# A change to a kernel

A Trainium2 kernel in raw Bass. Each change is traced through the code before it is run; then its result is given, and at the end why.

## The inputs

From the reference program:

~~~python
kernel_name = 'mk_perceiver_d2_seqx_r4_950e23'
~~~

The reference program's inputs, by name, type and shape:

~~~text
x: float32 [8, 64, 512]
ctx_512: float32 [8, 1601, 128]
L0_xattn_Wq: float32 [512, 512]
L0_xattn_Wkv_expand: float32 [1024, 128]
L0_xattn_Wout: float32 [512, 512]
L0_attn_w_qkv: float32 [512, 1536]
L0_attn_w_proj: float32 [512, 512]
L0_ffn_Wg: float32 [2, 512, 8]
L0_ffn_bg: float32 [2, 8]
L0_ffn_Wup: float32 [6, 512, 256]
L0_ffn_bup: float32 [6, 256]
L0_ffn_Wsw: float32 [6, 256, 256]
L0_ffn_bsw: float32 [6, 256]
L0_ffn_Wdn: float32 [6, 256, 512]
L0_ffn_bdn: float32 [6, 512]
L0_ffn_Wsu: float32 [512, 512]
L0_ffn_bsu: float32 [512]
L0_ffn_Wsa: float32 [256, 256]
L0_ffn_bsa: float32 [256]
L0_ffn_Wsd: float32 [512, 512]
L0_ffn_bsd: float32 [512]
L1_xattn_Wq: float32 [2048, 512]
L1_xattn_w_kc_q: float32 [16, 128, 384]
L1_xattn_w_kc_kv: float32 [16, 128, 128]
L1_xattn_W_qr: float32 [16, 384, 64]
L1_xattn_W_kr: float32 [16, 128, 64]
L1_xattn_Wo: float32 [512, 2048]
L1_attn_W_in: float32 [4384, 512]
L1_attn_conv_w: float32 [2304, 4]
L1_attn_conv_b: float32 [2304]
L1_attn_dt_bias: float32 [32]
L1_attn_A_log: float32 [32]
L1_attn_D_param: float32 [32]
L1_attn_norm_w: float32 [2048]
L1_attn_W_out: float32 [512, 2048]
L1_ffn_gate_w: float32 [512, 8]
L1_ffn_Wg: float32 [8, 512, 256]
L1_ffn_Wu: float32 [8, 512, 256]
L1_ffn_Wd: float32 [8, 256, 512]
L1_ffn_A: float32 [8, 512, 16]
L1_ffn_B: float32 [8, 16, 512]
~~~

## The kernel

This version passes the check below. Parts that the changes do not touch are left out, as marked.

~~~python
from contextlib import ExitStack
import numpy as np
import concourse.bass as bass
from concourse import mybir
F32 = mybir.dt.float32
F32R = mybir.dt.float32r
BF16 = mybir.dt.bfloat16
ALU = mybir.AluOpType
ACT = mybir.ActivationFunctionType
AX_X = mybir.AxisListType.X
P = 128
B, S, H = 8, 64, 512
T = B * S
# ... lines 14 to 22 left out
XH, XQ, XR = 16, 384, 64
QT = XQ // P
# ... lines 25 to 58 left out
CONSTANTS, CONSTANT_COLS = offsets([
    ("ident", P), ("mean", P), ("rope", P), ("causal", S), ("upto", S), ("after", P),
    ("cos_b", S), ("sin_b", S), ("cos_q", QT * S), ("sin_q", QT * S),
# ... lines 62 to 70 left out
def shape_constants():
# ... lines 72 to 96 left out
    tiles = lambda a: a.reshape(QT, P, S).transpose(1, 0, 2)
    own = query_order()
    by_source = np.concatenate([own[P:2 * P], own[:P], own[2 * P:]])
    put("cos_q", tiles(np.cos(fq)[own]))
# ... lines 101 to 113 left out
def lay_out(i):
# ... lines 115 to 167 left out
    to_rotary = i["L1_xattn_W_qr"][:, own, :].reshape(XH, QT, P, XR).transpose(0, 2, 1, 3).reshape(XH, P, QT * XR)
# ... lines 169 to 238 left out
def perceiver_stack(nc, x_in, ctx_first, ctx_in, weights, small_in, constants_in, rope_k_in, rotary_in_dram, x_out):
    starts = plan_starts()
    last_stage = LAST_STAGE
    with ExitStack() as held:
        def sb(name, shape, dt=F32, scope=None):
            return (scope or held).enter_context(nc.sbuf_tensor(name, shape, dt))
        def sem(name):
            return held.enter_context(nc.semaphore(name))
# ... lines 247 to 256 left out
        psum = held.enter_context(nc.psum_tensor("psum", [P, 8, 512], F32))
        def bank(k):
            return psum[:, k, :]
        def by_batch(ap):
            return ap.rearrange("p (b s) -> p b s", s=S)
# ... lines 262 to 293 left out
        with ExitStack() as scope:
# ... lines 295 to 297 left out
            logit_p = psum[:, 4, 0:32].rearrange("p (g e) -> p g e", g=G)
            gate_p = psum[:, 4, 32:288].rearrange("p (a g e) -> p a g e", a=8, g=G)
            sum_p = psum[:, 4, 288:292].rearrange("p (g o) -> p g o", g=G)
            pairs_p = psum[:, 5, :].rearrange("p (a g e j) -> p a g e j", a=2, g=G, e=NE)
# ... lines 302 to 317 left out
        with ExitStack() as scope:
            hk_pair = sb("hk_pair", [P, 2, 2, T], F32R, scope)
            by_sin, shift, rotary_q = xc, xc[:, QT, :], rstd
            turned = sb("turned", [P, 2, QT, T], F32, scope)
            rotary_w = sb("rotary_w", [P, ROTARY_HEADS, QT * XR + P], F32, scope)
# ... lines 323 to 398 left out
        q_halves_moved, q_rotary, q_rotary_in = sem("q_halves_moved"), sem("q_rotary"), sem("q_rotary_in")
# ... lines 400 to 402 left out
        q_by_cos, q_by_sin, q_rotated = sem("q_by_cos"), sem("q_by_sin"), sem("q_rotated")
# ... lines 404 to 537 left out
        def _(pool):
# ... lines 539 to 549 left out
            def context_steps(b, buffer, reused):
# ... lines 551 to 562 left out
                pool.tensor_tensor(kv[:, early, :], kv[:, early, :], kv_turn[:, early, :], ALU.add).then_inc(kv_half, 1)
                if reused:
                    pool.wait_ge(qu_low, 4 * b - 2)
                pool.tensor_tensor(kv[:, late, :], kv[:, late, :], kv_turn[:, late, :], ALU.add).then_inc(kv_step, 1)
# ... lines 567 to 589 left out
            def first_context_steps():
                half = CD // 2
                pool.wait_ge(ctx_loaded, 16)
                for a, tiles in enumerate((slice(0, 7), slice(7, KT))):
# ... lines 594 to 602 left out
                    pool.tensor_tensor(kv[:, tiles, :], kv[:, tiles, :], kv_turn[:, tiles, :], ALU.add
# ... lines 604 to 726 left out
        def pair_bank(h):
            return 1 if h % 2 == 0 else 5
# ... lines 729 to 746 left out
        def _(pe):
# ... lines 748 to 986 left out
            def two_tiles(n, slot, act, first_bank, signal, kts=FT):
                chunk_ready(n)
                wide(slot, 0, act, bank(first_bank), kts).then_inc(signal, 1)
                wide(slot, kts, act, bank(first_bank + 1), kts).then_inc(chunk_used, 1)
# ... lines 991 to 1051 left out
                    if norm is not None and m == FT - 1:
                        means(norm, (0, 1))
                    for k in range(2):
                        mm = product(bank(4 + m), quarter_tile(n + m // 2, 2 * (m % 2) + k),
                                     lambda part, k=k: mid_pairs[:, e % 2, part, k, :],
                                     stop=e == NE - 1 and k == 1)
                    if m % 2:
                        mm.then_inc(chunk_used, 1)
                    elif e == NE - 1:
                        mm.then_inc(mixed_out, 1)
            if runs("C"):
                layer_norm(2, 2)
            for p in range(2 if runs("C") else 0):
                if p:
                    second_opening()
                else:
                    n = up_chunk(0, 0, 0)
                    pe.wait_ge(setup, 10)
                    chunk_ready(n)
                    chunk_ready(n + 1)
                    normal_tiles(2, [(bank(0), lambda f: quarter_tile(n, f), chunk_used),
                                     (bank(1), lambda f: quarter_tile(n + 1, f), chunk_used),
                                     (bank(4)[0:NE, :], gate_tile(0), logits)])
                up_tile(p, 1, 0)
                turn_logits(p)
                if p:
                    up_tile(p, 1, 1)
                    second_products(p, 0)
                    up_tile(p, 2, 0)
                    turn_rows(p)
                    up_tile(p, 2, 1)
                    pe.wait_ge(hid_high, 2 * (NE + 1) + 2)
                else:
                    second_products(p, 0)
                    up_tile(p, 1, 1)
                    turn_rows(p)
                    pe.wait_ge(hid_high, 2 + 1)
                    up_tile(p, 2, 0)
                pe.wait_ge(rows_in, p + 1)
                for e in range(4):
                    spread_row(e, C_SPREAD_BANKS[e])
                second_products(p, 1)
                if p == 0:
                    up_tile(p, 2, 1)
                for m in (0, 3, 1, 2):
                    pe.wait_ge(spread_in, SPREAD_0[p] + (3, 5, 6, 4)[m])
                    pe.matmul(bank(4 + m), bias_r[:, m * P:(m + 1) * P], w_rows[:, :], start=True, stop=False)
                down_products(p, 0)
                for e in range(2, NE):
                    second_products(p, e)
                    if e < NE - 1:
                        up_tiles(p, e + 1)
                    down_products(p, e - 1)
                down_products(p, NE - 1, 3 if p else None)
            if runs("D"):
                layer_norm(3, 2)
                def head_states(h):
                    n = DB + 2 * h - 1
                    chunk_ready(n)
                    pe.wait_ge(hk_low, h)
                    wide(n % 2, 0, xn, bank(0)).then_inc(chunk_used, 1)
                def turn_keys(b, part, k_bank):
                    if isinstance(b, int) and b == 0:
                        pe.wait_ge(kv_step, 3)
                    elif part == 0:
                        pe.wait_ge(kv_half, b)
                    elif part == 2:
                        pe.wait_ge(kv_step, 3 * b + 3)
                    for k in range(*KEY_TILES[part]):
                        rows = P if k < KT - 1 else LASTK
                        at = (k - KEY_TILES[part][0]) * P
                        mm = pe.transpose(bank(k_bank)[:, at:at + rows], kv[0:rows, k, :],
                                          constant("ident", rows)[:, 0:rows])
                    mm.then_inc(keys_t, 1)
                def first_keys(part):
                    pe.wait_ge(keys_high, part) if part else pe.wait_ge(hk_low, XH)
                    turn_keys(0, part, KEYS_BANK)
                def head_queries(h):
                    n = query_chunk(h)
                    chunk_ready(n)
# ... lines 1132 to 1140 stand in the diff
                            first_keys(1)
                        if k == 1:
                            mm.then_inc(q_big, 1)
                            if h == XH - 1:
                                first_keys(2)
                    mm.then_inc(chunk_used, 1)
                def rotary_queries(h, k_bank=4):
                    slot = h % ROTARY_HEADS
                    if h in (0, 2, ROTARY_HEADS):
                        pe.wait_ge(rotary_loaded[(0, 2, ROTARY_HEADS).index(h)], 16)
                    if h:
                        pe.wait_ge(q_rotary_in, h)
                    pe.wait_ge(q_rotated, QT * h + QT)
                    for side in range(2):
                        pe.matmul(bank(k_bank)[side * XR:(side + 1) * XR, :], rotary_w[:, slot, side * XR:(side + 1) * XR],
                                  turned[:, h % 2, side, :], start=True, stop=False)
                    for side in range(2):
                        mm = pe.matmul(bank(k_bank)[side * XR:(side + 1) * XR, HALVES[side]],
                                       rotary_w[:, slot, 2 * XR:3 * XR], turned[:, h % 2, 2, HALVES[side]],
                                       start=False, stop=True)
                    mm.then_inc(q_rotary, 1)
                def latent_queries(h, k_bank=7):
                    pe.wait_ge(q_rotary_in, h + 1)
                    if h:
                        pe.wait_ge(q_lat_in, h + 1)
                    pe.matmul(bank(k_bank), rotary_w[:, h % ROTARY_HEADS, QT * XR:QT * XR + P], rotary_q[:, :],
                              start=True, stop=True).then_inc(q_lat, 1)
                for n in (DB, DB + 1):
                    chunk_ready(n)
                normal_tiles(3, [(bank(0), slot_tile(DB % 2, 0), chunk_used)],
                             [(bank(6), slot_tile((DB + 1) % 2, 0), chunk_used)])
                for h in range(XH):
                    head_queries(h)
                    if h == XH - 2:
                        first_keys(0)
                    if h == XH - 1:
                        first_keys(3)
                    if h:
                        rotary_queries(h - 1)
                    if h < XH - 2:
                        head_states(h + 2)
                    if h:
                        latent_queries(h - 1)
                def score_row(i, k, r, chunks=range(4)):
                    unit, buffer, keys = 8 * i + k, k % 2, (k // 4) % 2
                    if r == 0:
                        pe.wait_ge(qu_low, unit + 1)
                        if k % 4 == 0:
                            pe.wait_ge(keys_low, 4 * (2 * i + k // 4) + 4)
                    banks = row_banks(unit, r)
                    for c in chunks:
                        if isinstance(unit, int) and (unit, r) == (1, 0):
                            pe.wait_ge(exp_done, 6 if c < 3 else 9)
                        elif banks == (0, 1, 2, 3):
                            pe.wait_ge(exp_done, 6 * unit + 3 * r + (1, 1, 2, 3)[c])
                        elif r == 0 and c == 3:
                            pe.wait_ge(q_rotary_in, XH - 1)
                        elif r == 1 and c == 2:
                            pe.wait_ge(q_rotary_in, XH)
                        elif r == 1 and c == 3:
                            pe.wait_ge(q_lat_in, XH + 1)
                        product(bank(banks[c])[:, 0:402],
                                lambda part: q_pair[:, buffer, part, r * P:(r + 1) * P],
                                lambda part, c=c: kv_t[:, keys, part, 400 * c:400 * c + 402],
                                start=True, stop=True).then_inc(scored, 1)
                def turn_exp(i, k, q, k_bank):
                    if q == 0:
                        pe.wait_ge(exp_done, 6 * (8 * i + k) + 9)
                    for t in range(2 * q, min(2 * q + 2, KT)):
                        rows = P if t < KT - 1 else LASTK
                        for r in range(2):
                            at = (t % 2) * 256 + r * P
                            mm = pe.transpose(bank(k_bank)[0:rows, at:at + P],
                                              expo[:, k % 2, r, t * P:t * P + rows], constant("ident"))
                    mm.then_inc(exp_t, 1)
                def add_values(i, k, q):
                    unit, buffer = 8 * i + k, (k // 4) % 2
                    if q == 0:
                        if k % 4 == 0:
                            pe.wait_ge(values_split, 2 * i + k // 4 + 1)
                        pe.wait_ge(inverted, unit + 1)
                        pe.wait_ge(context_done, unit + 1)
                        for r in range(2):
                            pe.transpose(bank(6)[:, 256 + P * r:256 + P * r + P],
                                         sums[:, 1, r:r + 1].broadcast_to([P, P]), constant("ident"))
                    pe.wait_ge(exp_t_low, 7 * unit + q + 1)
                    for t in range(2 * q, min(2 * q + 2, KT)):
                        rows = P if t < KT - 1 else LASTK
                        cols = slice((t % 2) * 256, (t % 2) * 256 + 256)
                        mm = product(bank(6)[:, 0:256],
                                     lambda part, t=t, rows=rows: kv_pair[0:rows, buffer, part, t, :],
                                     lambda part, rows=rows, cols=cols: expo_t[0:rows, q % 4, part, cols],
                                     start=t == 0, stop=t == KT - 1)
                    if q == 6:
                        mm.then_inc(context_sum, 1)
                def value_latents(h, slot, buffer):
                    chunk_ready(D3B + h)
                    pe.wait_ge(ctx_low, h + 1)
                    return product(bank(buffer), tile_of(slot, 0), lambda part: ctx_pair[:, buffer, part, :],
                                   start=True, stop=True)
                def units(i, last):
                    for k in range(8):
                        unit, batch = 8 * i + k, turned_batch(i, k, last)
                        groups = context_groups(k, last)
                        per_values = {4: (1, 1, 1, 1), 5: (1, 2, 1, 1) if k % 4 == 0 else (2, 1, 1, 1), 6: (2, 2, 1, 1)
                                      }[len(groups)]
                        groups = iter(groups)
                        def turn(count):
                            for _ in range(count):
                                kind, q, k_bank, (before, n) = next(groups)
                                if before == "keys":
                                    pe.wait_ge(keys_low, 4 * batch + n + 1)
                                else:
                                    pe.wait_ge(exp_t_low, 7 * unit + n + 1)
                                if kind == "keys":
                                    turn_keys(batch, q, k_bank)
                                else:
                                    turn_exp(i, k, q, k_bank)
                        def turn_ahead(q):
                            if q == 0:
                                pe.wait_ge(exp_t_low, 7 * unit + 7)
                            if k < 7:
                                turn_exp(i, k + 1, q, TURN_BANKS[q])
                            elif not last:
                                turn_exp(i + 1, 0, q, TURN_BANKS[q])
                        if k < 7:
                            score_row(i, k + 1, 1)
                        elif not last:
                            score_row(i + 1, 0, 1)
                        if last and k == 7:
                            value_latents(0, D3B % 2, 0).then_inc(chunk_used, 1)
                        for q in range(4):
                            add_values(i, k, q)
                            turn(per_values[q])
                            if last and k == 7 and q == 0:
                                value_latents(1, (D3B + 1) % 2, 1).then_inc(lat_done, 1)
                        if k < 6:
                            score_row(i, k + 2, 0)
                        elif not last:
                            score_row(i + 1, k - 6, 0)
                        for q in range(3):
                            add_values(i, k, 4 + q)
                            turn_ahead(q)
                score_row(0, 0, 0)
                pe.wait_ge(q_by_cos, 2 * XH - 1)
                score_row(0, 0, 1, range(2))
                pe.wait_ge(q_lat_in, XH)
                rotary_queries(XH - 1, 7)
                latent_queries(XH - 1, 3)
                score_row(0, 0, 1, range(2, 4))
                score_row(0, 1, 0)
                for q in range(3):
                    turn_exp(0, 0, q, TURN_BANKS[q])
                for i in range(B // 2 - 1):
                    units(i, False)
                units(B // 2 - 1, True)
                def latent_outputs(h, n, slot, first_tile, buffer, last=False):
                    chunk_ready(n)
                    pe.wait_ge(lat_low, h + 1)
                    for m in range(FT):
                        if isinstance(h, int) and h == 0 and m == 2:
                            pe.wait_ge(context_done, 4 * B + 1)
                            open_sums((2,))
                        if last and m == FT - 1:
                            means(4, (0,))
                        mm = product(bank(4 + m), tile_of(slot, first_tile + m),
                                     lambda part: lat_pair[:, buffer, part, :], stop=last)
                        if last and m < FT - 1:
                            mm.then_inc(d_out, 1)
                    mm.then_inc(chunk_used, 1)
                open_sums((0, 1, 3))
                latent_outputs(0, D3B + 1, (D3B + 1) % 2, 1, 0)
                def latent_head(h, j):
                    slot = (D3B + j) % 2
                    value_latents(h, slot, j % 2).then_inc(lat_done, 1)
                    latent_outputs(h - 1, D3B + h, slot, 1, 1 - j % 2)
                latent_head(2, 2)
                with pe.Fori(1, 7) as i:
                    for j in (1, 2):
                        latent_head(2 * i + j, j)
                latent_head(XH - 1, XH - 1)
                latent_outputs(XH - 1, D3B + XH, (D3B + XH) % 2, 0, (XH - 1) % 2, True)
            if runs("E"):
                layer_norm(4, 1)
                chunk_ready(EB)
                normal_tiles(4, [(bank(conv_bank(0, 0)), slot_tile(EB % 2, 0), bc_done),
                                 (bank(conv_bank(0, 1)), slot_tile(EB % 2, FT), chunk_used)])
                dt_w = small_at("dt_w").rearrange("p (k h) -> p k h", h=MH)
                for g in range(G):
                    for k in range(FT):
                        mm = pe.matmul(bank(2)[:, g * MH:(g + 1) * MH], xc[:, k, g * P:(g + 1) * P], dt_w[:, k, :],
                                       start=k == 0, stop=k == FT - 1)
                mm.then_inc(dt_done, 1)
                def state_scores():
                    pe.wait_ge(conv_silu, 2)
                    for g in range(G):
                        for half in range(2):
                            cols = slice((2 * g + half) * S, (2 * g + half + 1) * S)
                            mm = pe.matmul(bank(7)[half * S:(half + 1) * S, g * S:(g + 1) * S], bc_t[:, 0, cols],
                                           bc_t[:, 1, cols], start=True, stop=True)
                    mm.then_inc(g_done, 1)
                def inner_tiles(i):
                    chunk_ready(EB + 1 + 2 * i)
                    for m in range(2):
                        if i:
                            pe.wait_ge(conv_step, 6 * i + 3 * m + 3)
                        wide((EB + 1) % 2, FT * m, xn, bank(conv_bank(i + 1, m))).then_inc(chunk_used if m else xs_done, 1)
                def gate_tiles(i):
                    if i:
                        pe.wait_ge(gate_silu, 2 * i)
                    else:
                        pe.wait_ge(dt_step, 1)
                    two_tiles(EB + 2 + 2 * i, EB % 2, xn, 2, gate_done)
                def decay_sums(i):
                    if i:
                        pe.wait_ge(mixed, 2 * i)
                    else:
                        pe.wait_ge(g_masked, 1)
                    for half in range(2):
                        pe.wait_ge(decay_ready, 2 * i + half + 1)
                        pe.wait_ge(decay_low, 2 * i + half + 1)
                        for part in range(2):
                            mm = pe.matmul(bank(6 + half), after_r[:, :],
                                           decay_in[:, i % 2, part, 2 * half:2 * half + 2, :, :]
                                           .rearrange("p g h t -> p (g h t)"), start=part == 0, stop=part == 1)
                        mm.then_inc(decay_sum, 1)
                def turn_inner(i):
                    pe.wait_ge(conv_silu, 2 * i + 4)
# ... lines 1369 to 1426 left out
            if runs("F"):
# ... lines 1428 to 1466 left out
                def expert_f(e, n, slot):
                    pe.wait_ge(silu_done, 2 * (2 * NE + e))
                    two_tiles(n, slot, xn, 0, first)
                    pe.wait_ge(mid_low, 2 * (2 * NE + e))
                    two_tiles(n + 1, 1 - slot, xn, 2, second)
# ... lines 1472 to 1476 left out
        def _(act):
# ... lines 1478 to 1522 left out
            def attention_inverse(u):
# ... lines 1524 to 1527 left out
                act.activation(inv[:, :, :], psum[:, first:first + 2, 0:2 * P], ACT.Ln).then_inc(inv_log, 1)
# ... lines 1529 to 1618 left out
            if runs("D"):
                layer_norm(3)
                def latent_queries_in(h):
                    act.wait_ge(q_lat, h + 1)
                    act.copy(big[:, :].rearrange("p (b c) -> p b c", b=B)[:, :, h * S:(h + 1) * S],
                             by_batch(bank(7 if h < XH - 1 else 3))).then_inc(q_lat_in, 1)
# ... lines 1625 to 1627 left out
                def moved_halves(h):
# ... lines 1629 to 1631 left out
                    for to in range(2):
                        act.copy(shift[to * XR:(to + 1) * XR, :], bank(3)[(1 - to) * XR:(2 - to) * XR, :]
                                 ).then_inc(q_halves_moved, 1)
                def rotary_queries_in(h):
                    act.wait_ge(q_rotary, h + 1)
# ... lines 1637 to 1676 left out
                def exps(i, k, r, step):
                    buffer = k % 2
                    banks = row_banks(8 * i + k, r)
                    if step == 0:
                        act.wait_ge(max_done, 2 * (8 * i + k) + r + 1)
                        act.activation(expo[:, buffer, r, 0:800].rearrange("p (c n) -> p c n", c=2),
                                       psum[:, banks[0]:banks[0] + 2, 0:400], ACT.Exp, bias=neg_m[:, r:r + 1],
# ... lines 1684 to 1694 left out
                def head_context(h, buffer):
                    act.copy(by_batch(ctx_pair[:, buffer, 0, :]),
# ... lines 1697 to 1883 left out
        def _(dve):
# ... lines 1885 to 1923 left out
            def add_tile(m, k):
                dve.tensor_tensor(x[:, m, :], x[:, m, :], bank(k), ALU.add).then_inc(x_ready, 1)
# ... lines 1926 to 1950 left out
            def rope_parts(f):
                for side, (out, raw) in enumerate(((q_t[:, :], q_raw), (k_t[:, 0, :], k_raw))):
# ... lines 1953 to 1955 left out
                    for to, table in ((out, "cos_b"), (raw[:, :], "sin_b")):
                        dve.tensor_tensor(by_batch(to), by_batch(bank(side)), over_batches(constant(table)),
                                          ALU.mult).then_inc(rope_steps, 1)
            def rope_sums(f):
                for side, out in enumerate((q_t[:, :], k_t[:, 0, :])):
                    dve.wait_ge(qk_turned, 2 * f + side + 1)
                    dve.tensor_tensor(out, out, bank(side), ALU.add).then_inc(rope_steps, 1)
            def attention_shifts(u):
                dve.wait_ge(scores, u + 1)
                score_blocks = [psum[:, 3 + 2 * pair:5 + 2 * pair, 0:4 * S].rearrange("p h (c k) -> p h c k", k=S)
# ... lines 1966 to 1969 left out
                for pair in range(2):
                    heads = slice(2 * pair, 2 * pair + 2)
                    dve.wait_ge(maxed, 2 * u + pair + 1)
                    dve.tensor_tensor(prob[:, u % 2, heads, :, :], score_blocks[pair],
                                      neg_max[:, heads, :].unsqueeze(3).broadcast_to([P, 2, 4, S]), ALU.add
# ... lines 1975 to 2023 left out
            def take_top(value, count, weights_in):
# ... lines 2025 to 2031 left out
                step(dve.tensor_tensor(pairs_p[:, 0, :, :, :], pairs_p[:, 0, :, :, :], ties_s[:, :, :, :], ALU.add))
                step(dve.tensor_reduce(gate_p[:, 3, :, :], pairs_p[:, 0, :, :, :], AX_X, ALU.add))
# ... lines 2034 to 2043 left out
            def gate_c(p):
# ... lines 2045 to 2049 left out
                step(dve.tensor_tensor(gate_p[:, 0, :, :], logit_p, over_tokens, ALU.add))
                step(dve.tensor_reduce(gate_col[:, 0, :, :], gate_p[:, 0, :, :], AX_X, ALU.max))
                step(dve.tensor_tensor(gate_s[:, 0, :, :], logit_p, over_tokens, ALU.add))
# ... lines 2053 to 2055 left out
                step(dve.tensor_reduce(gate_col[:, 1, :, :], gate_p[:, 4, :, :], AX_X, ALU.add))
# ... lines 2057 to 2060 left out
            def gate_f():
# ... lines 2062 to 2065 left out
                step(dve.tensor_reduce(gate_col[:, 1, :, :], gate_p[:, 2, :, :], AX_X, ALU.add))
# ... lines 2067 to 2071 left out
                step(dve.tensor_reduce(sum_p, gate_p[:, 4, :, :], AX_X, ALU.add))
# ... lines 2073 to 2113 left out
                for m in range(2):
                    dve.wait_ge(mid_step, 4 * expert + m + 1)
                    dve.tensor_tensor(mid[:, m, :], mid[:, m, :], wide_w[:, 0, :], ALU.mult).then_inc(mid_step, 1)
                for m in range(2):
                    dve.wait_ge(mid_step, 4 * expert + m + 3)
                    dve.tensor_copy(mid_pairs[:, 0, 0, m, :], mid[:, m, :]).then_inc(mid_high, 1)
                for m in range(2):
                    dve.wait_ge(mid_high, 2 * expert + m + 1)
                    low(mid_pairs[:, 0, 1, m, :], mid[:, m, :], mid_pairs[:, 0, 0, m, :]).then_inc(mid_low, 1)
            def middle_f(e):
                expert = 2 * NE + e
                for m in range(2):
                    dve.wait_ge(silu_done, 2 * expert + m + 1)
                    dve.tensor_tensor(act_o[:, m, :], act_o[:, m, :], wide_w[:, e, :], ALU.mult).then_inc(mid_step, 1)
                for m in range(2):
                    dve.wait_ge(second, expert + 1) if m == 0 else dve.wait_ge(chunk_used, f_chunks(e)[1] + 1)
                    dve.wait_ge(mid_step, 4 * expert + m + 1)
                    dve.tensor_tensor(bank(2 + m), act_o[:, m, :], bank(2 + m), ALU.mult).then_inc(mid_step, 1)
                for m in range(2):
                    dve.wait_ge(mid_high, 2 * expert + m + 1)
                    low(mid_pairs[:, e % 2, 1, m, :], bank(2 + m), mid_pairs[:, e % 2, 0, m, :]).then_inc(mid_low, 1)
            def sum_ready(p, m, last_chunk):
                if p < 2 and m % 2 or m == FT - 1:
                    dve.wait_ge(chunk_used, last_chunk + (m + 1) // FT)
                else:
                    dve.wait_ge(mixed_out, 2 * p + (m // 2 if p < 2 else m) + 1)
            if runs("C"):
                layer_norm(2)
                bias_in = small_at("c_down_bias", W_ROWS)
                select_in()
                dve.tensor_copy(bias_r[:, :], bias_in).then_inc(bias_set, 1)
                dve.wait_ge(bias_set, 1)
                low(bias_r[64:W_ROWS, :], bias_in[64:W_ROWS, :], bias_r[64:W_ROWS, :])
                dve.memset(wide_w[:, GATED:NE, :], 1.0)
                for p in range(2):
                    hidden_low(p, 0)
                    gate_c(p)
                    products_c(p, 0)
                    rows_copy(p)
                    hidden_low(p, 1)
                    weighted_c(p, 0)
                    middle_low(p, 0)
                    for e in range(1, NE):
                        products_c(p, e)
                        weighted_c(p, e)
                        if e < NE - 1:
                            hidden_low(p, e + 1)
                        middle_low(p, e)
                        if p and e == 2:
                            for m in range(FT):
                                dve.tensor_tensor(x[:, m, :], x[:, m, :], xc[:, m, :], ALU.add).then_inc(x_kept, 1)
                    last_chunk = CB + C_CHUNKS * (p + 1) - 1
                    for m in range(FT):
                        sum_ready(p, m, last_chunk)
                        if p == 0:
                            dve.tensor_tensor(sq[:, m, :], xc[:, m, :], bank(4 + m), ALU.add).then_inc(second_in, 1)
                            if m:
                                dve.wait_ge(second_high, m)
                                low(xn[:, 1, m - 1, :], sq[:, m - 1, :], xn[:, 0, m - 1, :]).then_inc(second_low, 1)
                        else:
                            dve.wait_ge(x_kept, m + 1)
                            add_tile(m, 4 + m)
                    if p == 0:
                        dve.wait_ge(second_high, FT)
                        low(xn[:, 1, FT - 1, :], sq[:, FT - 1, :], xn[:, 0, FT - 1, :]).then_inc(second_low, 1)
            if runs("D"):
                layer_norm(3)
                cos_q = constant("cos_q").rearrange("p (k s) -> p k s", k=QT)
                sin_q = constant("sin_q").rearrange("p (k s) -> p k s", k=QT)
                def states_low(h):
                    dve.wait_ge(hk_high, h + 1)
                    low(hk_pair[:, h % 2, 1, :], bank(6 if h == 1 else 0), hk_pair[:, h % 2, 0, :]).then_inc(hk_low, 1)
                def two_tiles(ap):
                    return ap.rearrange("p k (b s) -> p k b s", s=S)
                def two_tables(ap):
                    return ap[:, 0:2, :].unsqueeze(2).broadcast_to([P, 2, B, S])
                def pair_by_sin(h):
                    dve.wait_ge(q_big, h + 1)
                    if h:
                        dve.wait_ge(q_rotated, QT * h - 1)
# ... lines 2194 to 2217 stand in the diff
                    pair_by_sin(h)
# ... lines 2219 to 2226 stand in the diff
                def keys_in(b, buffer, part, k_bank):
                    dve.wait_ge(keys_high, 5 * b + part + (1 if part < 3 else 2))
                    at, width = key_columns(part)
                    ins = low(kv_t[:, buffer, 1, at:at + width], bank(k_bank)[:, 0:width],
                              kv_t[:, buffer, 0, at:at + width])
                    if part == 3:
                        ins = low(kv_t[:, buffer, 1, CTX:CTX + 1], bank(k_bank)[:, width - 1:width],
                                  kv_t[:, buffer, 0, CTX:CTX + 1])
                    ins.then_inc(keys_low, 1)
                def unit_queries(i, k):
                    unit = 8 * i + k
                    dve.wait_ge(qu_high, unit + 1)
                    low(q_pair[:, k % 2, 1, :], big[:, bass.ds(256 * unit, 256)], q_pair[:, k % 2, 0, :]
                        ).then_inc(qu_low, 1)
                def half_max(i, k, r, half):
                    row = 2 * (8 * i + k) + r
                    banks = row_banks(8 * i + k, r)
                    first = banks[2 * half]
                    dve.wait_ge(scored, 4 * row + 2 * half + 2)
                    if banks[2 * half + 1] == first + 1:
                        dve.tensor_reduce(part_max[:, r, half:half + 1], psum[:, first:first + 2, 0:402],
                                          mybir.AxisListType.XY, ALU.max).then_inc(max_part, 1)
                    else:
                        dve.tensor_reduce(part_max[:, r, 2:3], bank(banks[3])[:, 0:402], AX_X, ALU.max)
                        dve.tensor_reduce(part_max[:, r, 1:2], bank(first)[:, 0:402], AX_X, ALU.max).then_inc(max_part, 1)
                def row_max(i, k, r):
                    half_max(i, k, r, 1)
                    dve.wait_ge(max_part, 2 * (2 * (8 * i + k) + r) + 2)
                    parts = 2 if row_banks(8 * i + k, r) == (0, 1, 2, 3) else 3
                    dve.tensor_reduce(neg_m[:, r:r + 1], part_max[:, r, 0:parts], AX_X, ALU.max, negate=True
                                      ).then_inc(max_done, 1)
                def row_scales(i, k):
                    unit = 8 * i + k
                    dve.wait_ge(exp_done, 6 * unit + 9)
                    dve.tensor_reduce(sums[:, 0, :], part_sum[:, k % 2, :, :], AX_X, ALU.add).then_inc(summed, 1)
                    dve.wait_ge(summed, unit + 1)
                    dve.reciprocal(sums[:, 1, :], sums[:, 0, :]).then_inc(inverted, 1)
                def exp_t_in(i, k, q, k_bank):
                    dve.wait_ge(exp_t_high, 7 * (8 * i + k) + q + 1)
                    rows, width = (P, 512) if q < 6 else (LASTK, 256)
                    low(expo_t[0:rows, q % 4, 1, 0:width], bank(k_bank)[0:rows, 0:width],
                        expo_t[0:rows, q % 4, 0, 0:width]).then_inc(exp_t_low, 1)
                def head_context(h, buffer):
                    dve.wait_ge(ctx_high, h + 1)
                    dve.tensor_tensor(by_batch(ctx_pair[:, buffer, 1, :]),
                                      big[:, :].rearrange("p (b c) -> p b c", b=B)[:, :, bass.ds(h * S, S)],
                                      by_batch(ctx_pair[:, buffer, 0, :]).bitcast(F32), ALU.subtract
                                      ).then_inc(ctx_low, 1)
                def latents_in(h, buffer):
                    dve.wait_ge(lat_high, h + 1)
                    low(lat_pair[:, buffer, 1, :], bank(buffer), lat_pair[:, buffer, 0, :]).then_inc(lat_low, 1)
                def units(i, last):
                    for k in range(8):
                        unit, batch = 8 * i + k, turned_batch(i, k, last)
                        groups = context_groups(k, last)
                        count = len(groups)
                        groups = iter(groups)
                        def turned_in(count):
                            for _ in range(count):
                                kind, q, k_bank, _ = next(groups)
                                if kind == "keys":
                                    keys_in(batch, 1 if k < 4 else 0, q, k_bank)
                                else:
                                    exp_t_in(i, k, q, k_bank)
                        second_row = (i, k + 1) if k < 7 else None if last else (i + 1, 0)
                        first_row = (i, k + 2) if k < 6 else None if last else (i + 1, k - 6)
                        exp_t_in(i, k, 2, TURN_BANKS[2])
                        if second_row is not None:
                            half_max(*second_row, 1, 0)
                            row_max(*second_row, 1)
                        ends = last and k == 7
                        if ends:
                            latents_in(0, 0)
                        turned_in(1)
                        if ends:
                            latents_in(1, 1)
                        if first_row is not None:
                            unit_queries(*first_row)
                        turned_in(count - 1)
                        if last and k >= 6:
# ... lines 2307 to 2338 left out
            if runs("E"):
                layer_norm(4)
                conv_w = small_at("conv_w")
                def convolve(v, tile, m):
                    acc = by_batch(conv_acc[:, m, :])
                    for t in range(CONV_K - 1):
# ... lines 2345 to 2350 left out
                        dve.scalar_tensor_tensor(out=acc[:, :, late:], in0=by_batch(bank(conv_bank(v, m)))[:, :, 0:S - late],
                                                 scalar=conv_w[:, w:w + 1], in1=acc[:, :, late:], op0=ALU.mult, op1=ALU.add
# ... lines 2353 to 2356 left out
                dve.tensor_copy(after_r[:, :], constant("after"))
                convolve(0, IT, 0)
                dve.wait_ge(dt_done, 1)
                dve.tensor_tensor(dt, heads(bank(2)[:, 0:G * MH]), small_at("dt_bias").unsqueeze(1).broadcast_to([P, G, MH]),
                                  ALU.add).then_inc(dt_step, 1)
# ... lines 2362 to 2368 left out
                dve.tensor_tensor(dt_s[:, 0, :], dt_s[:, 1, :], dt_s[:, 4, :], ALU.add).then_inc(dt_step, 1)
# ... lines 2370 to 2404 left out
                def outputs(i):
                    y = [psum[:, 4:6, G * S * m:G * S * (m + 1)].rearrange("p e (g t) -> p e g t", t=S) for m in range(2)]
                    dve.wait_ge(y_done, i + 1)
                    for m in range(2):
                        for half in range(2):
                            sums = bank(4 + half)[:, G * S * m:G * S * (m + 1)].rearrange("p (g t) -> p g t", t=S)
                            dve.scalar_tensor_tensor(out=sums, in0=by_parity(xs_t[:, i % 2, m, :], half),
                                                     scalar=small_at("skip")[:, 2 * i + m:2 * i + m + 1], in1=sums,
                                                     op0=ALU.mult, op1=ALU.add).then_inc(y_added, 1)
# ... lines 2414 to 2445 left out
                def squares_added(c):
                    for kk in range(2):
# ... lines 2448 to 2451 left out
                        else:
                            dve.wait_ge(sq_added, tile)
                            square = bank(4 + kk) if c >= 2 else y_sq[:, kk, :]
                            dve.tensor_tensor(sq_sum[:, :], sq_sum[:, :], square, ALU.add).then_inc(sq_added, 1)
# ... lines 2456 to 2471 left out
                for m in range(FT):
# ... lines 2473 to 2477 left out
                    dve.tensor_tensor(x[:, m, :], x[:, m, :], y_sum[:, m % 2, :], ALU.add).then_inc(x_ready, 1)
# ... lines 2479 to 2513 left out
~~~

## The check

Each version is built for the chip and then run in the instruction-level simulator with its race detector on. The run must end, and the outputs must be finite and agree with the reference within bounds. A version can fail by a data race, a semaphore race, a deadlock, NaN or inf, wrong values, a read of memory that it has not written, or a refusal by the build. The simulator fills memory that was never written with NaN and refuses most reads of bytes that still belong to an earlier tile.

## Change 1, to the kernel above

~~~diff
--- before.py
+++ after.py
@@ -1132,9 +1132,9 @@
                     pe.wait_ge(hk_low, h + 1)
                     for k in range(QT):
                         if k == 0 and h >= 2:
-                            pe.wait_ge(q_by_cos, 2 * (h - 2) + 1)
+                            pe.wait_ge(q_rotated, QT * (h - 2) + 2)
                         elif k == 2 and h:
-                            pe.wait_ge(q_by_cos, 2 * h)
+                            pe.wait_ge(q_rotated, QT * h)
                         mm = product(bank(pair_bank(h) + k if k < 2 else 3), tile_of(n % 2, k),
                                      lambda part: hk_pair[:, h % 2, part, :], start=True, stop=True)
                         if k == 0 and h == XH - 1:
@@ -2194,24 +2194,25 @@
                     dve.tensor_tensor(two_tiles(by_sin[:, 0:2, :]), two_tiles(psum[:, pair_bank(h):pair_bank(h) + 2, :]), two_tables(sin_q),
                                       ALU.mult).then_inc(q_by_sin, 1)
                 def pair_by_cos(h):
-                    if h >= 2:
-                        dve.wait_ge(q_rotary, h - 1)
-                    dve.tensor_tensor(two_tiles(turned[:, h % 2, 0:2, :]), two_tiles(psum[:, pair_bank(h):pair_bank(h) + 2, :]), two_tables(cos_q),
+                    dve.tensor_tensor(two_tiles(psum[:, pair_bank(h):pair_bank(h) + 2, :]), two_tiles(psum[:, pair_bank(h):pair_bank(h) + 2, :]), two_tables(cos_q),
                                       ALU.mult).then_inc(q_by_cos, 1)
                 def last_by_cos(h):
                     dve.wait_ge(q_halves_moved, 2 * h + 2)
-                    dve.tensor_tensor(by_batch(turned[:, h % 2, 2, :]), by_batch(bank(3)),
+                    dve.tensor_tensor(by_batch(bank(3)), by_batch(bank(3)),
                                       over_batches(cos_q[:, 2, :]), ALU.mult).then_inc(q_by_cos, 1)
                 def last_by_sin(h):
                     if h:
                         dve.wait_ge(q_rotated, QT * h)
+                    dve.wait_ge(q_halves_moved, 2 * h + 2)
                     dve.tensor_tensor(by_batch(by_sin[:, 2, :]), by_batch(shift),
                                       over_batches(sin_q[:, 2, :]), ALU.mult).then_inc(q_by_sin, 1)
                 def rotated(h, k):
                     dve.wait_ge(q_by_cos, 2 * h + k // 2 + 1)
                     dve.wait_ge(q_by_sin, 2 * h + k // 2 + 1)
-                    tile = turned[:, h % 2, k, :]
-                    dve.tensor_tensor(tile, tile, by_sin[:, (1, 0, 2)[k], :], ALU.add).then_inc(q_rotated, 1)
+                    if k == 0 and h >= 2:
+                        dve.wait_ge(q_rotary, h - 1)
+                    dve.tensor_tensor(turned[:, h % 2, k, :], bank(pair_bank(h) + k if k < 2 else 3),
+                                      by_sin[:, (1, 0, 2)[k], :], ALU.add).then_inc(q_rotated, 1)
                 states_low(0)
                 states_low(1)
                 for h in range(XH):
@@ -2219,8 +2220,8 @@
                     pair_by_cos(h)
                     rotated(h, 0)
                     rotated(h, 1)
+                    last_by_sin(h)
                     last_by_cos(h)
-                    last_by_sin(h)
                     rotated(h, 2)
                     if h < XH - 2:
                         states_low(h + 2)
~~~

### Trace

1. Hunks in order.
   - PE `head_queries`: the k == 0 wait moves from `q_by_cos` to `q_rotated >= QT*(h-2)+2`. The k == 2 wait becomes `q_rotated >= QT*h`. These guard banks pair_bank(h), pair_bank(h)+1 and 3.
   - DVE `pair_by_cos`: the output moves from `turned` to the same two PSUM banks, and its `q_rotary` wait goes.
   - `last_by_cos`: the output is now bank 3, in place.
   - `last_by_sin`: gains a `q_halves_moved` wait and now precedes `last_by_cos`.
   - `rotated`: reads PSUM plus `by_sin`, writes `turned`, and takes over the `q_rotary` wait at k == 0.

2. Operand rules. `pair_by_cos` has one PSUM tensor input and one table in SBUF, and its output is fp32 in PSUM. `rotated` reads one bank and `by_sin`, an SBUF tensor, so only one input is in PSUM. The Trainium skill's PSUM page allows one PSUM tensor input and 4-byte writes from VectorE, and both hold. All operands start at partition 0. In place, each element is written at the address it was read from, with no shifted overlap. The two-bank AP is the one already used as input.

3. Values. For k = 0, bank*cos + by_sin[1]; for k = 1, bank+1 with by_sin[0]; for k = 2, bank 3 with by_sin[2]. The same products and sums come out, and cos and sin tables are unchanged. `pair_by_sin` must read the raw bank before cos overwrites it, and in `for h` it stands before `pair_by_cos(h)`. Act must read raw bank 3 before `last_by_cos`, which still waits `q_halves_moved >= 2*h+2`, two increments per head.

4. Does PE overwrite a bank too early? At h = 2, bank 1 is rewritten after `q_rotated >= 2`: rotated(0,0) and rotated(0,1) have read banks 1 and 2. At h = 9 the count is 23 = 3*7+2, the two pair tiles of head 7 in banks 5 and 6. At h = 15 it is 41, head 13. For bank 3, h = 1 waits 3, h = 9 waits 27, h = 15 waits 45, which is rotated(h-1,2), the last reader. For h = 0 and h = 1 the first pair banks are new to this loop as before.

5. Is there a cycle? PE head_queries(9) at k == 2 needs rotated(8,2). That needs rotated(8,0), which waits `q_rotary >= 7`, that is rotary_queries(6), issued by PE in iteration 7. That product waited for q_rotated 21, head 6, complete earlier. At h = 2, rotated(2,0) waits `q_rotary >= 1`, rotary_queries(0) from PE iteration 1. At h = 15 it waits 14, rotary_queries(13) from iteration 14. `last_by_sin(h)` needs Act's halves of head h, which `last_by_cos(h)` needed at nearly the same place. Act's own waits in `moved_halves` are left out; the counts of `q_by_sin` and `q_by_cos` keep their meaning per head. No cycle is seen.

6. `turned` reuse. rotated(h,0) waits `q_rotary >= h-1`, so rotary_queries(h-2) has finished with `turned[:, h % 2]`. Tiles 1 and 2 follow that wait on the same queue. The first write to each tile is now `rotated` itself, and PE reads only after `q_rotated >= 3h+3`. For h = 0 and 1 there is no earlier rotary read.

7. Reads after writes on DVE. rotated(h,0) waits q_by_cos 2h+1 and q_by_sin 2h+1; rotated(h,2) waits 2h+2 on both. With `last_by_sin` first, each semaphore still gets one pair and one last increment per head in that order. The shifted halves are read after the new wait `q_halves_moved >= 2h+2`, which closes the swap.

8. A leftover wait: `pe.wait_ge(q_by_cos, 2 * XH - 1)` before `score_row(0, 0, 1, range(2))`. It now says only that pair_by_cos(15) finished, while rotated(15,0) and rotated(15,1) still read banks 5 and 6. `row_banks` is left out, but these may well be those banks. Does anything else order them? score_row(0,0,0) ran first and waited `qu_low >= 1` and `keys_low >= 4`. The DVE head loop ends at `states_low(h + 2)`, and `keys_in` is defined after it, so the fourth keys_in is issued after rotated(15,2). The Trainium skill gives VectorE a strict FIFO. The passing code leans on in-order finishing too: in `half_max` only the second reduce increments `max_part`, and `keys_in` part 3 increments on its second `low`. So keys_low 4 covers those reads.

9. The end of bank 3: latent_queries(15, 3) follows rotary_queries(15, 7), which waits `q_rotated >= 48`, the last read of bank 3. Closed.

10. The new write after read on one engine. pair_by_sin(h) reads the two banks and pair_by_cos(h), the next instruction, writes them, with no wait between. Elsewhere, `pair_by_sin` waits `q_rotated >= QT*h - 1` before rewriting `by_sin`, and `last_by_sin` waits QT*h, both pure write-after-read on DVE. That is a sign such a wait may be demanded. Against it, the skill's VectorE page warns of a stale read after a write; in a write after read on a FIFO lane datapath the earlier op takes its inputs before the later op's results reach memory. Both walk the same two banks in the same element order, so the writer stays behind the reader. This code does carry redundant waits, for step 8's `q_by_cos` 31 was already implied by rotated(15,0) before keys_in. The point is not fully closed: a detector that asks for a semaphore here would report a data race at h = 0.

11. Bank conflicts. While DVE writes the pair banks, PE writes banks 3, 4, 7 or 0, or head h+1's other pair. While DVE writes bank 3, Act has finished both moves, and PE's next write there is held by `q_rotated >= 3h+3`. None is found.

12. Weighing: counts, values, operand rules and progress hold at h = 0, 1, 2, 9 and 15. The riskiest new access is the write of pair_by_cos(h) over the banks pair_by_sin(h) has just read; it has only program order on DVE, `pair_by_sin(h)` ahead of `pair_by_cos(h)`, with no wait between. The forecast is a pass, with a data race there as the main alternative.

Verdict before the run: it passes the check (chance of passing: 64 in 100).

### Result

The version failed with a data race.

~~~text
PsumBankConflict: PSUM bank conflict (core 0): PE WRITE(psum) and the earlier DVE READ(psum) both use PSUM bank 5, partitions 0-31, and nothing orders them: the earlier instruction is DVE instruction #483 and engine PE is only synchronized with DVE instructions through #482.
Prior Instruction I-13882 : DVE TensorTensor wait:S[q_rotary]>=14 out=[dt.float32@turned_set+1536:[[3072, 128], [1, 512]]] in=[dt.float32@psum_set+2560:[[4096, 128], [1, 512]], dt.float32@xc_set+512:[[2048, 128], [1, 512]]] op=AluOpType.add  update:S[q_rotated]++1
Current Instruction I-4850 :  PE Matmult wait:S[q_by_cos]>=31 out=[dt.float32@psum_set+2560:[[4096, 128], [1, 402]]] in=[dt.float32r@kv_t_set:[[6408, 128], [1, 402]], dt.float32r@q_pair_set+128:[[1024, 128], [1, 128]]] start_tensor_calc=True stop_tensor_calc=False tile_size=(128, 128) tile_position=(0, 0) 
~~~

## Trying a fix

Step 8 names this fault, then dismisses it. I-4850 carries its leftover wait, q_by_cos >= 31; DVE #483, I-13882, is rotated(15,0) reading bank 5. PE is credited only through #482. The repair must wait for rotated(15,1), increment 3*15 + 2 = 47.

~~~diff
--- before.py
+++ after.py
@@ -1283,5 +1283,5 @@
                             turn_ahead(q)
                 score_row(0, 0, 0)
-                pe.wait_ge(q_by_cos, 2 * XH - 1)
+                pe.wait_ge(q_rotated, QT * XH - 1)
                 score_row(0, 0, 1, range(2))
                 pe.wait_ge(q_lat_in, XH)
~~~

Count 47 includes rotated(15,0) and rotated(15,1), the last readers of banks 5 and 6. Those need only q_rotary >= 14, which rotary_queries(13) gives earlier in PE order, so no cycle appears. Banks 1 and 2 are covered by q_rotated >= 45 in head 15, bank 3 by 48. The detector passed the DVE pair writes up to head 15. The remaining risk is a left-out line on Act that still relies on q_by_cos. Chance of passing: 88 in 100.

The patched version passed the check.

The run confirms that a count of 47 closes the race and hides no second fault in the simulator; the patched version was not run on a chip. It cures the fault with one wait sized for the later of the two reads, so the product into bank 5 also waits for `rotated(15, 1)`, and it keeps the whole change; the score products give up their overlap with `rotated(15, 0)` and `rotated(15, 1)`. "Those need only q_rotary >= 14" is incomplete: `rotated` also waits on `q_by_cos` and `q_by_sin`. The try also rests on `row_banks`, which is left out: the message names bank 5 alone, and that the second score product writes bank 6 is inferred.

## Why change 1 failed

The Trainium skill's PSUM page gives the rule: a TensorE write and a VectorE access to one bank and quadrant must be ordered. Before the change `pair_by_cos(15)` was the last reader of its pair, so its own increment of `q_by_cos` was a sufficient guard. On a chip an overlap would raise `PSUM_COLLISION` and corrupt the read, or the scores could replace the product first.

The trace in hindsight. Step 8 found the exact wait and the exact readers, then closed them wrongly. It said "So keys_low 4 covers those reads", assuming that DVE's `keys_in` posts batch 0's four `keys_low` increments. After the head loop the printed code has the definition of `keys_in` and one call, inside `units` with the batch from `turned_batch`; no call is printed for the batch 0 keys that `first_keys` turns.

`first_keys` spoke against the assumption: parts 1 to 3 reuse `KEYS_BANK` after waiting for `keys_high`, while `keys_in` reads its bank after `keys_high`. Another engine therefore likely makes the first low parts. The message shows that neither `keys_low` nor `qu_low` ordered PE after the read.

The test available before the run was simple: `q_by_cos` reaches 31 at `pair_by_cos(15)`, ahead of both new reads. Step 10's remark that the old wait was redundant falls with the same assumption, and so does step 11's "None is found". Step 10's own doubt, the in-place write after `pair_by_sin`, also stands in the patched version, where the check accepts it. Step 12 named that write as the riskiest access, but the race is between the reads in `rotated` and the score products.

To carry over. When a change moves the last read of a PSUM bank to a later instruction, recheck every wait on the old reader's semaphore, including those after the loop that reuse the bank. Accept another semaphore as cover only when the increment that completes the waited count is shown to be ordered after the read.
